# A change to a kernel

A Trainium2 kernel in raw Bass. Each change is traced through the code before it is run; then its result is given, and at the end why.

## The inputs

From the reference program:

~~~python
kernel_name = 'mk_adj_resnorm_d2_adj_r2_12f4eb'
_drawn_inputs = setup_inputs
def setup_inputs(seed: int=0):
    np.random.seed(seed)
    _w = jnp.asarray
    def _rec_inputs():
        import jax
        import jax.numpy as jnp
        _gk = jax.random.key(seed)
        x = -0.0002928 + 1 * jax.random.normal(jax.random.fold_in(_gk, 1), (16, 512, 256), jnp.float32)
        _w = (1.0 + jnp.arange(512, dtype=jnp.float32)) ** (-0.5)
        _w = _w / _w.mean()
        _pij = jnp.clip(0.0078125 * _w[:, None] * _w[None, :], 0.0, 1.0)
        _a = jax.random.uniform(jax.random.fold_in(_gk, 2), (16, 512, 512)) < _pij
        _a = jnp.logical_or(_a, jnp.eye(512, dtype=bool))
        _af = _a.astype(jnp.float32)
        _af = _af * jax.random.uniform(jax.random.fold_in(_gk, 3), (16, 512, 512), jnp.float32, 0.05, 1)
        adj = _af
        return (x, adj)
    x, adj = _rec_inputs()
    def _L0_gnn_setup():
        import jax, jax.numpy as jnp
        import numpy as np
        N = 4096
        F = 256
        C = 256
        key = jax.random.key(seed)
        k1, k2, k3 = jax.random.split(key, 3)
        X = jax.random.normal(k1, (1, N, F), dtype=jnp.float32)
        A = jax.random.uniform(k2, (1, N, N), dtype=jnp.float32)
        kernel = jax.random.normal(k3, (F, C), dtype=jnp.float32) * (1.0 / np.sqrt(F))
        bias = jnp.zeros((C,), dtype=jnp.float32)
        return {'X': X, 'A': A, 'kernel': kernel, 'bias': bias}
    _L0_gnn_all = _L0_gnn_setup()
    _L0_gnn_in = {k: v for k, v in _L0_gnn_all.items() if k in ('kernel', 'bias')}
    del _L0_gnn_all
    def _L1_gnn_setup():
        import jax, jax.numpy as jnp
        import numpy as np
        B, N, DIN, DOUT, K = (4, 1024, 256, 256, 3)
        key = jax.random.key(seed)
        ks = jax.random.split(key, 8)
        X = jax.random.normal(ks[0], (B, N, DIN), dtype=jnp.float32)
        A = jax.random.uniform(ks[1], (B, N, N), dtype=jnp.float32)
        Wv = jax.random.normal(ks[2], (DIN, DOUT), dtype=jnp.float32) * 0.02
        bv = jax.random.normal(ks[3], (DOUT,), dtype=jnp.float32) * 0.02
        aw = jax.random.normal(ks[4], (2 * DOUT, 1), dtype=jnp.float32) * 0.05
        ab = jax.random.normal(ks[5], (1,), dtype=jnp.float32) * 0.05
        Wk = jax.random.normal(ks[6], (K, DIN, DOUT), dtype=jnp.float32) * 0.02
        bk = jax.random.normal(ks[7], (K, DOUT), dtype=jnp.float32) * 0.02
        return {'X': X, 'A': A, 'Wv': Wv, 'bv': bv, 'aw': aw, 'ab': ab, 'Wk': Wk, 'bk': bk}
    _L1_gnn_all = _L1_gnn_setup()
    _L1_gnn_in = {k: v for k, v in _L1_gnn_all.items() if k in ('Wv', 'bv', 'aw', 'ab', 'Wk', 'bk')}
    del _L1_gnn_all
    return {'x': x, 'adj': adj, 'L0_gnn_kernel': _L0_gnn_in['kernel'], 'L0_gnn_bias': _L0_gnn_in['bias'], 'L1_gnn_Wv': _L1_gnn_in['Wv'], 'L1_gnn_bv': _L1_gnn_in['bv'], 'L1_gnn_aw': _L1_gnn_in['aw'], 'L1_gnn_ab': _L1_gnn_in['ab'], 'L1_gnn_Wk': _L1_gnn_in['Wk'], 'L1_gnn_bk': _L1_gnn_in['bk']}
def setup_inputs(seed=0):
    import zlib
    import numpy as np
    out = dict(_drawn_inputs(seed))
    spreads = {'L0_gnn_bias': (0.0, 0.1)}
    factors = {'L1_gnn_Wv': 2.96, 'L1_gnn_bv': 8.0, 'L1_gnn_aw': 3.019}
    for name, (base, spread) in spreads.items():
        noise = np.random.default_rng([zlib.crc32(name.encode()), seed]).standard_normal(out[name].shape)
        drawn = base * np.exp(spread * noise) if base else spread * noise
        out[name] = jnp.asarray(drawn.astype(out[name].dtype))
    for name, factor in factors.items():
        out[name] = (out[name] * factor).astype(out[name].dtype)
    return out
~~~

## The kernel

This version passes the check below. Parts that the changes do not touch are left out, as marked.

~~~python
from contextlib import ExitStack
import concourse.bass as bass
from concourse import mybir
F32 = mybir.dt.float32
F32R = mybir.dt.float32r
ALU = mybir.AluOpType
ACT = mybir.ActivationFunctionType
AX_X = mybir.AxisListType.X
P = 128
SLOPE = 0.2
NORM_EPS = 1e-5
SUM_EPS = 1e-12
def graph_layers(nc, x, adj, adj_t, kern, bias, wv, bv, aw, ab, wk, bk, out):
    G, N, F = x.shape
    NB = N // P
# ... lines 16 to 23 left out
    out_rows = out.rearrange("g (b p) f -> (g b) p f", p=P)
    def graph_of(rows, t):
        return rows[bass.ds(t, NB), :, :].rearrange("b p f -> p b f")
    with ExitStack() as ctx:
        def sb(name, shape, dt=F32):
            return ctx.enter_context(nc.sbuf_tensor(name, shape, dt))
        def sem(name):
            return ctx.enter_context(nc.semaphore(name))
        agg_ps = [ctx.enter_context(nc.psum_tensor(f"agg_ps{f}", [P, N], F32)) for f in range(FB)]
        ring = [ctx.enter_context(nc.psum_tensor(f"ring{i}", [P, 512], F32)) for i in range(NB)]
        turn_ps = [ctx.enter_context(nc.psum_tensor(f"turn_ps{f}", [P, N], F32)) for f in range(FB)]
        target_ps = turn_ps[0]
        def spare_ps(i):
            return agg_ps[i // 2][:, (i % 2) * F:(i % 2 + 1) * F]
        w2s_hi, w2s_lo = sb("w2s_hi", [P, FB, NE], F32R), sb("w2s_lo", [P, FB, NE], F32R)
        w1_hi, w1_lo = sb("w1_hi", [P, FB, F], F32R), sb("w1_lo", [P, FB, F], F32R)
        w0_hi, w0_lo = sb("w0_hi", [P, FB, F], F32R), sb("w0_lo", [P, FB, F], F32R)
        kern_hi, kern_lo = sb("kern_hi", [P, FB, F], F32R), sb("kern_lo", [P, FB, F], F32R)
        bias0 = sb("bias0", [P, F])
        bias1 = sb("bias1", [P, F])
# ... lines 44 to 46 left out
        minus_half = sb("minus_half", [P, NB])
        a_t = [sb(f"a_t{k}", [P, NB, N]) for k in range(2)]
        a_nat = sb("a_nat", [P, NB, N])
        xin = [sb(f"xin{k}", [P, NB, F]) for k in range(2)]
        ah_hi, ah_lo = sb("ah_hi", [P, NB, N], F32R), sb("ah_lo", [P, NB, N], F32R)
        diag = sb("diag", [P, NB, P])
        deg = sb("deg", [P, NB])
        deg1 = sb("deg1", [P, NB])
        dh = [sb(f"dh{k}", [P, NB]) for k in range(2)]
        xd_hi, xd_lo = sb("xd_hi", [P, NB, F], F32R), sb("xd_lo", [P, NB, F], F32R)
        y_hi, y_lo = sb("y_hi", [P, FB, N], F32R), sb("y_lo", [P, FB, N], F32R)
        h0 = sb("h0", [P, NB, F])
        r0 = sb("r0", [P, NB, F])
        x1 = [sb(f"x1_{k}", [P, NB, F]) for k in range(2)]
        x1t_hi, x1t_lo = sb("x1t_hi", [P, FB, N], F32R), sb("x1t_lo", [P, FB, N], F32R)
# ... lines 62 to 64 left out
        u0 = sb("u0", [P, NB, F])
        u1 = sb("u1", [P, NB, F])
        v2_hi, v2_lo = sb("v2_hi", [P, NB, NE], F32R), sb("v2_lo", [P, NB, F], F32R)
        exp_a = sb("exp_a", [P, NB, N])
        exp_b = sb("exp_b", [P, NB, N])
        s_hi, s_lo = sb("s_hi", [P, NB, N], F32R), sb("s_lo", [P, NB, N], F32R)
        row_sum = sb("row_sum", [P, NB])
        row_inv = sb("row_inv", [P, NB])
# ... lines 73 to 79 stand in the diff
        var_eps = [sb(f"var_eps{k}", [P, NB]) for k in range(2)]
        rstd = [sb(f"rstd{k}", [P, NB]) for k in range(2)]
        shift = [sb(f"shift{k}", [P, NB]) for k in range(2)]
        pace = sb("pace", [P, 1])
# ... lines 84 to 89 left out
        bv_rep = exp_b[:, 3, 0:F]
        dots = exp_b[:, 3, F:2 * F]
        bk_rep = h1[:, 0:3, :]
# ... lines 93 to 99 left out
        ld_nat = sem("ld_nat")
        out_free = sem("out_free")
# ... lines 102 to 113 left out
        sv1_done = sem("sv1_done")
# ... lines 115 to 119 left out
        u1_done = sem("u1_done")
        u0_done = sem("u0_done")
        x1_done = sem("x1_done")
        exp_done = sem("exp_done")
# ... lines 124 to 129 stand in the diff
        r0_done = sem("r0_done")
        stat0_done = sem("stat0_done")
        agr0_done = sem("agr0_done")
        eps0_done = sem("eps0_done")
        shift0_done = sem("shift0_done")
# ... lines 135 to 140 left out
        sum_done = sem("sum_done")
        inv_done = sem("inv_done")
        v1_done = sem("v1_done")
        v1_lo_done = sem("v1_lo_done")
        h1_done = sem("h1_done")
        r1_done = sem("r1_done")
        stat1_done = sem("stat1_done")
        agr1_done = sem("agr1_done")
        eps1_done = sem("eps1_done")
        shift1_done = sem("shift1_done")
        deg_done = sem("deg_done")
        deg1_done = sem("deg1_done")
        dh_done = sem("dh_done")
        diag_done = sem("diag_done")
        s_done = sem("s_done")
        low_done = sem("low_done")
        ah_lo_done = sem("ah_lo_done")
        u0_bias_done = sem("u0_bias_done")
        rstd0_done = sem("rstd0_done")
        rstd1_done = sem("rstd1_done")
# ... lines 161 to 164 left out
        def diagonal(tensor, width):
            full = tensor[:, 0, 0:P]
            return bass.AP(full.tensor, full.offset, [list(full.ap[0]), [width + P, NB], [1, P]])
# ... lines 168 to 170 left out
        def _(sp):
            def load_x(t, k):
                sp.dma_start(xin[k][:, :, :], graph_of(x_rows, t)).then_inc(ld_x[k], 16)
            def load_nat(t):
                sp.dma_start(a_nat[:, :, :], graph_of(adj_rows, t)).then_inc(ld_nat, 16)
            def load_at_block(t, k, j):
                sp.dma_start(a_t[k][:, j, :], adj_t_rows[bass.ds(t + j, 1), :, :].rearrange("b p f -> p (b f)"))\
# ... lines 178 to 181 left out
            def store(t):
                sp.wait_ge(out_done, t + 4)
                sp.dma_start(graph_of(out_rows, t), y_out[:, :, :]).then_inc(out_free, 16)
            def ahead(t, k):
                sp.wait_ge(x1_done, t + 4)
                load_x(t + 8, k)
                sp.wait_ge(deg_done, t + 8)
                load_nat(t + 8)
                for j in range(NB):
                    sp.wait_ge(s_done, t + j + 1)
                    load_at_block(t + 8, k, j)
            def load_weights(dst, w, landed):
                sp.dma_start(dst, w.rearrange("(f p) n -> p f n", p=P)).then_inc(landed, 16)
# ... lines 195 to 199 left out
            load_weights(w2s_raw[:, :, 0:F], wk[2], ld_w)
            load_weights(w1_raw, wk[1], ld_w)
            load_weights(w0_raw, wk[0], ld_w)
            sp.wait_ge(deg_done, 4)
# ... lines 204 to 206 left out
            ahead(0, 0)
            with sp.Fori(4, 4 * (G - 4) - 3, 8) as t0:
                for half in range(2):
                    t = t0 + 4 * half
# ... lines 211 to 219 stand in the diff
                for n, (l_hi, l_lo, r_hi, r_lo) in enumerate(terms):
                    pe.matmul(dst[:, 0:r_hi.shape[-1]], l_hi, r_hi, start=(start and n == 0), stop=False)
                    pe.matmul(dst[:, 0:r_lo.shape[-1]], l_hi, r_lo, start=False, stop=False)
                    last = pe.matmul(dst[:, 0:r_hi.shape[-1]], l_lo, r_hi, start=False,
                                     stop=(stop and n == len(terms) - 1))
                return last
            def aggregate(t, between=None, early=False):
                pe.wait_ge(ah_lo_done, t + 4)
                pe.wait_ge(xd_lo_done, t + 4)
                for f in range(FB):
                    if not early:
                        pe.wait_ge(u0_done, t - 8 + FS * (f + 1))
                    cols = slice(f * P, (f + 1) * P)
                    terms = [(xd_hi[:, j, cols], xd_lo[:, j, cols], ah_hi[:, j, :], ah_lo[:, j, :])
                             for j in range(NB)]
                    if f == 0:
                        three_passes(agg_ps[f], terms[:1], stop=False)
                        if between:
                            between()
                        last = three_passes(agg_ps[f], terms[1:], start=False)
                    else:
                        last = three_passes(agg_ps[f], terms)
                    last.then_inc(agg_done, FS)
            def times_kernel(t, first=False):
                pe.wait_ge(y_lo_done, t + 4)
                for i in range(NB):
                    if not first:
                        pe.wait_ge(u1_done, t - 4 + i + 1)
                    rows = slice(i * P, (i + 1) * P)
                    three_passes(ring[i], [(y_hi[:, f, rows], y_lo[:, f, rows], kern_hi[:, f, :], kern_lo[:, f, :])
                                           for f in range(FB)]).then_inc(kern_done, 1)
            def turn_x1(t, k, first=False):
                pe.wait_ge(x1_done, t + 4)
                for f in range(FB):
                    if not first:
                        pe.wait_ge(exp_done if f == 0 else x1t_lo_done, t)
                    for i in range(NB):
                        last = pe.transpose(turn_ps[f][:, i * P:(i + 1) * P], x1[k][:, i, f * P:(f + 1) * P],
                                            ident[:, :])
                    last.then_inc(turn_done, FS)
            def x1_rows(f, i):
                rows = slice(i * P, (i + 1) * P)
                return x1t_hi[:, f, rows], x1t_lo[:, f, rows]
            def times_w2(t, first=False):
                pe.wait_ge(x1t_lo_done, t + 4)
                for i in range(NB):
                    pe.wait_ge(h0_done if first else h1_done, (t + 4 if first else t) - 4 + i + 1)
                    three_passes(ring[i], [(*x1_rows(f, i), w2s_hi[:, f, :], w2s_lo[:, f, :]) for f in range(FB)])\
                        .then_inc(u2_done, 1)
            def times_w1(t):
                for i in range(NB):
                    pe.wait_ge(v2_lo_done, t + i + 1)
                    three_passes(ring[i], [(*x1_rows(f, i), w1_hi[:, f, :], w1_lo[:, f, :]) for f in range(FB)])\
                        .then_inc(uw1_done, 1)
            def times_w0(t, last=False):
                pe.wait_ge(y_lo_done, t + 4 if last else t + 8)
                for i in range(NB):
                    three_passes(spare_ps(i), [(*x1_rows(f, i), w0_hi[:, f, :], w0_lo[:, f, :]) for f in range(FB)])\
                        .then_inc(uw0_done, 1)
            def spread_targets(t):
                pe.wait_ge(score_done, t + 4)
                for i in range(NB):
                    last = pe.transpose(target_ps[:, i * P:(i + 1) * P],
                                        score[:, i, 1:2].to_broadcast([P, P]), ident[:, :])
                last.then_inc(target_done, 4)
            def times_s_v2(t):
                for i in range(NB):
                    pe.wait_ge(h0_done, t + 4 + i + 1)
                    rows = slice(i * P, (i + 1) * P)
                    for j in range(NB):
                        if i == 0:
                            pe.wait_ge(s_lo_done, t + j + 1)
                        done = three_passes(ring[i], [(s_hi[:, j, rows], s_lo[:, j, rows], v2_hi[:, j, :],
                                                       v2_lo[:, j, :])], start=(j == 0), stop=(j == NB - 1))
                    done.then_inc(sv2_done, 1)
            def times_s_v2_by_source(t):
                for j in range(NB):
                    pe.wait_ge(s_lo_done, t + j + 1)
                    for i in range(NB):
                        if j == 0:
                            pe.wait_ge(u1_done, t + i + 1)
                        rows = slice(i * P, (i + 1) * P)
                        done = three_passes(ring[i], [(s_hi[:, j, rows], s_lo[:, j, rows], v2_hi[:, j, :], v2_lo[:, j, :])],
# ... lines 303 to 320 stand in the diff
                if last:
                    times_w0(t, last)
                    times_s_v2_by_source(t)
# ... lines 324 to 339 stand in the diff
                for half in range(2):
                    graph(t0 + 4 * half, 1 - half)
            graph(4 * (G - 1), 1, last=True)
        @block.scalar
        def _(act):
            def high_adj(t, k, first=False):
                act.wait_ge(ld_at[k], loaded_at(k, t))
# ... lines 347 to 355 stand in the diff
                act.wait_ge(ld_x[k], loaded(k, t))
                act.wait_ge(dh_done, t + 4)
                if not first:
                    act.wait_ge(agg_done, t)
                for i in range(NB):
                    act.activation(xd_hi[:, i, :], xin[k][:, i, :], ACT.Copy, scale=dh[k][:, i:i + 1])\
# ... lines 362 to 369 left out
            def high_v2(t):
                for i in range(NB):
                    act.wait_ge(score_done, t + i + 1)
                    act.activation(v2_hi[:, i, 0:F], ring[i][:, 0:F], ACT.Copy).then_inc(v2_hi_done, 1)
            def take_u1(t, i):
                act.wait_ge(uw1_done, t + i + 1)
                act.activation(u1[:, i, :], ring[i][:, 0:F], ACT.Copy).then_inc(u1_done, 1)
# ... lines 377 to 379 left out
            def norm_x1(t, k, i):
                if i == 0:
                    act.wait_ge(shift0_done, t + 4)
                act.activation(x1[k][:, i, :], r0[:, i, :], ACT.Identity, scale=rstd[0][:, i:i + 1],
                               bias=shift[0][:, i:i + 1]).then_inc(x1_done, 1)
            def exps(t, j):
# ... lines 386 to 389 left out
                act.activation(exp_b[:, j, :], target_ps[:, :], ACT.Exp, bias=sj_slope[:, j:j + 1], scale=SLOPE)\
                   .then_inc(exp_done, 1)
            def high_s(t, j):
                act.wait_ge(s_done, t + j + 1)
                act.activation(s_hi[:, j, :], exp_b[:, j, :], ACT.Copy).then_inc(s_hi_done, 1)
# ... lines 395 to 406 stand in the diff
                for j in range(NB - 1):
                    exps(t, j)
                if not last:
                    high_y(t + 4, 0)
# ... lines 411 to 419 stand in the diff
                high_s(t, 3)
                take_u1(t, 3)
                if ahead:
                    row_sums(t + 8)
# ... lines 424 to 426 left out
                if not last:
                    norm_x1(t + 4, 1 - k, 0)
                high_v1(t, 2, 1)
                if not last:
                    norm_x1(t + 4, 1 - k, 1)
                high_v1(t, 3, 1)
                take_u0(t, 0)
                if not last:
                    norm_x1(t + 4, 1 - k, 2)
                take_u0(t, 1)
                if not last:
                    norm_x1(t + 4, 1 - k, 3)
# ... lines 439 to 450 stand in the diff
            high_xd(0, 0, first=True)
            high_y(0, 0)
            row_sums(4)
# ... lines 454 to 461 stand in the diff
                for half in range(2):
                    graph(t0 + 4 * half, 1 - half)
# ... lines 464 to 471 stand in the diff
                for i in range(first_block, first_block + 2):
                    dve.wait_ge(xd_hi_done, t + i + 1)
                    dve.scalar_tensor_tensor(xd_lo[:, i, :], xin[k][:, i, :], dh[k][:, i:i + 1],
                                             xd_hi[:, i, :].bitcast(F32), ALU.mult, ALU.subtract)\
                       .then_inc(xd_lo_done, 1)
            def low_y(t, f):
                dve.wait_ge(y_hi_done, t + FS * (f + 1))
                dve.tensor_tensor(y_lo[:, f, :], agg_ps[f][:, :], y_hi[:, f, :].bitcast(F32), ALU.subtract)\
                   .then_inc(y_lo_done, FS)
            def layer0_out(t, k, i):
                dve.wait_ge(kern_done, t + i + 1)
                dve.scalar_tensor_tensor(h0[:, i, :], ring[i][:, 0:F], dh[k][:, i:i + 1], bias0[:, :],
                                         ALU.mult, ALU.add).then_inc(h0_done, 1)
            def residual0(t, k, i):
                dve.wait_ge(h0_done, t + i + 1)
                dve.scalar_tensor_tensor(r0[:, i, :], h0[:, i, :], 0.0, xin[k][:, i, :],
                                         ALU.max, ALU.add).then_inc(r0_done, 1)
# ... lines 489 to 503 stand in the diff
                    dve.tensor_tensor(x1t_lo[:, f, :], turn_ps[f][:, :], x1t_hi[:, f, :].bitcast(F32), ALU.subtract)\
                       .then_inc(x1t_lo_done, FS)
            def take_v2(t):
                for s in range(NB + 1):
                    if s == NB:
                        source_scores(t)
                    if s < NB:
                        dve.wait_ge(u2_done, t + s + 1)
                        dve.tensor_copy(score[:, s, :], ring[s][:, S_J:S_I + 1]).then_inc(score_done, 1)
                    if s >= 1:
                        i = s - 1
                        dve.wait_ge(v2_hi_done, t + i + 1)
                        dve.tensor_tensor(v2_lo[:, i, :], ring[i][:, 0:F], v2_hi[:, i, 0:F].bitcast(F32),
                                          ALU.subtract).then_inc(v2_lo_done, 1)
            def source_scores(t):
                dve.wait_ge(score_done, t + 4)
                dve.tensor_scalar(sj[:, :], score[:, :, 0], score_bias[:, 0:1], None, ALU.add).then_inc(sj_done, 2)
                dve.tensor_scalar(sj_slope[:, :], score[:, :, 0], score_bias[:, 0:1], SLOPE, ALU.add, ALU.mult)\
# ... lines 522 to 525 left out
            def low_s(t, j):
                dve.wait_ge(s_hi_done, t + j + 1)
                dve.tensor_tensor(s_lo[:, j, :], exp_b[:, j, :], s_hi[:, j, :].bitcast(F32), ALU.subtract)\
                   .then_inc(s_lo_done, 1)
            def sum_rows(t, i):
# ... lines 531 to 539 stand in the diff
                                         ALU.mult, ALU.add).then_inc(v1_done, 1)
            def low_v1(t, i, n):
                dve.wait_ge(v1_hi_done, t + i + n)
                dve.tensor_tensor(v1_lo[:, i:i + n, :], v1[:, i:i + n, :], v1_hi[:, i:i + n, :].bitcast(F32),
                                  ALU.subtract).then_inc(v1_lo_done, n)
            def make_h1(t, i):
                dve.wait_ge(sv1_done, t + i + 1)
# ... lines 547 to 579 stand in the diff
                larger_exp(t, 3)
# ... lines 581 to 590 stand in the diff
                    layer0_out(t + 4, 1 - k, 0)
                low_s(t, 3)
                if not last:
# ... lines 594 to 601 left out
                    sum_rows(t, 0)
                    residual0(t + 4, 1 - k, 3)
                    invert_rows(t, 0)
                    layer0_stats(t + 4, 2)
                    make_v1(t, 0)
                    layer0_stats(t + 4, 3)
                    sum_rows(t, 1)
                    moments(t + 4, 0, stat0_done, agr0_done)
# ... lines 610 to 654 stand in the diff
            dve.tensor_copy(ah_hi[:, :, :], a_t[0][:, :, :]).then_inc(ah_hi_done, 4)
# ... lines 656 to 663 stand in the diff
            dve.wait_ge(diag_done, 4)
            dve.tensor_tensor(diagonal(ah_lo, N), diag[:, :, :], diagonal(ah_hi, N).bitcast(F32), ALU.subtract)\
               .then_inc(ah_lo_done, 4)
# ... lines 667 to 671 left out
            dve.tensor_tensor(kern_lo[:, :, :], kern_raw, kern_hi[:, :, :].bitcast(F32), ALU.subtract)\
# ... lines 673 to 675 left out
            done = 1
            for c in range(2):
                for f in range(FB):
                    dve.tensor_tensor_reduce(dots, wv_raw[:, f, :], aw_rep[:, c, :], 1.0, 0.0, ALU.mult, ALU.add,
                                             w2s_raw[:, f, F + c:F + c + 1]).then_inc(set_dve, 1)
                    done += 1
                    dve.wait_ge(set_dve, done)
                dve.tensor_tensor_reduce(dots, bv_rep, aw_rep[:, c, :], 1.0, 0.0, ALU.mult, ALU.add,
                                         bv_dot[:, c:c + 1]).then_inc(set_dve, 1)
                done += 1
                dve.wait_ge(set_dve, done)
            dve.scalar_tensor_tensor(score_bias[:, :], bv_dot[:, 0:1], ab_rep[:, :], bv_dot[:, 1:2],
                                     ALU.add, ALU.add)
            low_y(0, 0)
            dve.tensor_tensor(bias1[:, :], bk_rep[:, 0, :], bk_rep[:, 1, :], ALU.add)
# ... lines 691 to 693 left out
            done += 1
            low_y(0, 1)
            for s in range(NB + 2):
                if s < NB:
                    layer0_out(0, 0, s)
                if 1 <= s <= NB:
                    residual0(0, 0, s - 1)
                if s >= 2:
# ... lines 702 to 710 stand in the diff
                split = dve.tensor_tensor(lo[:, :, :], raw, hi[:, :, :].bitcast(F32), ALU.subtract)
            split.then_inc(weights_ready, 1)
            low_x1t(0)
            dve.wait_ge(weights_ready, 1)
            graph(0, 0, first=True)
            with dve.Fori(4, 4 * (G - 4) - 3, 8) as t0:
                for half in range(2):
                    graph(t0 + 4 * half, 1 - half)
# ... lines 719 to 727 stand in the diff
                if j == 0:
                    pool.wait_ge(ld_at[k], loaded_at(k, t))
                pool.wait_ge(max_done, t + j + 1)
                pool.tensor_tensor(exp_b[:, j, :], a_t[k][:, j, :], exp_a[:, j, :], ALU.mult).then_inc(s_done, 1)
            def degrees(t, k):
                pool.wait_ge(deg_done, t + 4)
                pool.tensor_tensor(deg1[:, :], deg[:, :], ones4[:, :], ALU.add).then_inc(deg1_done, 4)
                pool.wait_ge(deg1_done, t + 4)
                pool.tensor_tensor(dh[k][:, :], deg1[:, :], minus_half[:, :], ALU.pow).then_inc(dh_done, 4)
            def add_identity(t, k):
                pool.wait_ge(ld_at[k], loaded_at(k, t))
                pool.wait_ge(ah_lo_done, t)
                pool.tensor_tensor(diag[:, :, :], diagonal(a_t[k], N), on_diagonal, ALU.add).then_inc(diag_done, 2)
            def high_diagonal(t, k):
                pool.wait_ge(ah_hi_done, t + 4)
                pool.tensor_tensor(diagonal(ah_hi, N), diagonal(a_t[k], N), on_diagonal, ALU.add)\
                    .then_inc(diag_done, 2)
            def low_adj(t, k, j):
                if j == 0:
# ... lines 747 to 763 stand in the diff
                if not first:
                    root(t - 4, 1, eps1_done, rstd1_done)
                if ahead:
                    degrees(t + 8, k)
# ... lines 768 to 779 stand in the diff
            pool.wait_ge(const_ready, 3)
            pool.affine_select(out=ident[:, :], in_=ident[:, :], compare_op=ALU.not_equal, fill=1.0, base=0,
                               pattern=[[-1, P]], channel_multiplier=1).then_inc(const_ready, 1)
            pool.wait_ge(const_ready, 4)
            pool.memset(y_out[:, 0, 0:1], 0.0).then_inc(out_free, 16)
# ... lines 785 to 787 left out
            high_diagonal(4, 1)
            low_adj(4, 1, 0)
            low_adj(4, 1, 1)
# ... lines 791 to 796 stand in the diff
                for half in range(2):
                    graph(t0 + 4 * half, 1 - half)
# ... lines 799 to 805 stand in the diff
    import numpy as _np
    import concourse.bacc as _bacc
    from concourse import mybir as _mybir
# ... lines 809 to 823 left out
~~~

## The check

Each version is built for the chip and then run in the instruction-level simulator with its race detector on. The run must end, and the outputs must be finite and agree with the reference within bounds. A version can fail by a data race, a semaphore race, a deadlock, NaN or inf, wrong values, a read of memory that it has not written, or a refusal by the build. The simulator fills memory that was never written with NaN and refuses most reads of bytes that still belong to an earlier tile.

## Change 1, to the kernel above

~~~diff
--- before.py
+++ after.py
@@ -73,7 +73,7 @@
         v1 = sb("v1", [P, NB, F])
         v1_hi, v1_lo = sb("v1_hi", [P, NB, F], F32R), sb("v1_lo", [P, NB, F], F32R)
         h1 = sb("h1", [P, NB, F])
-        r1 = sb("r1", [P, NB, F])
+        r1 = [sb(f"r1_{k}", [P, NB, F]) for k in range(2)]
         y_out = sb("y_out", [P, NB, F])
         stats = [sb(f"stats{k}", [P, NB, 6]) for k in range(2)]
         mean_var = [sb(f"mean_var{k}", [P, NB, 2]) for k in range(2)]
@@ -124,6 +124,7 @@
         s_hi_done = sem("s_hi_done")
         v1_hi_done = sem("v1_hi_done")
         out_done = sem("out_done")
+        last_out_done = sem("last_out_done")
         xd_lo_done = sem("xd_lo_done")
         y_lo_done = sem("y_lo_done")
         h0_done = sem("h0_done")
@@ -211,9 +212,14 @@
                     ahead(t, 1 - half)
                     store(t - 4)
             ahead(4 * (G - 3), 1)
-            for g in range(G - 4, G):
+            for g in range(G - 4, G - 1):
                 store(4 * g)
-            sp.wait_ge(out_free, 16 * (G + 1))
+            for half in range(2):
+                blocks = slice(2 * half, 2 * half + 2)
+                sp.wait_ge(out_done, 4 * (G - 1) + half + 1)
+                sp.wait_ge(last_out_done, half + 1)
+                sp.dma_start(graph_of(out_rows, 4 * (G - 1))[:, blocks, :], y_out[:, blocks, :]).then_inc(out_free, 16)
+            sp.wait_ge(out_free, 16 * (G + 2))
         @block.tensor
         def _(pe):
             def three_passes(dst, terms, start=True, stop=True):
@@ -303,18 +309,20 @@
                                             start=(j == 0), stop=(j == NB - 1))
                         if j == NB - 1:
                             done.then_inc(sv2_done, 1)
-            def times_s_v1(t, i, last=False):
-                if i == 0:
-                    pe.wait_ge(v1_lo_done, t + 4)
+            def times_s_v1(t, i, sources=range(NB)):
+                pe.wait_ge(v1_lo_done, t + 4 if NB - 1 in sources else t + 1)
+                pe.wait_ge(v1_done, t + i + 1)
                 rows = slice(i * P, (i + 1) * P)
-                three_passes(ring[i], [(s_hi[:, j, rows], s_lo[:, j, rows], v1_hi[:, j, :], v1_lo[:, j, :])
-                                       for j in range(NB)]).then_inc(sv1_done, 1)
+                done = three_passes(ring[i], [(s_hi[:, j, rows], s_lo[:, j, rows], v1_hi[:, j, :], v1_lo[:, j, :])
+                                              for j in sources], start=0 in sources, stop=NB - 1 in sources)
+                if NB - 1 in sources:
+                    done.then_inc(sv1_done, 1)
             def graph(t, k, first=False, last=False):
                 times_w2(t, first)
-                if first or last:
+                if last:
                     spread_targets(t)
                 else:
-                    aggregate(t + 4, between=lambda: spread_targets(t))
+                    aggregate(t + 4, between=lambda: spread_targets(t), early=first)
                 times_w1(t)
                 if not last:
                     times_kernel(t + 4)
@@ -324,16 +332,18 @@
                 else:
                     times_s_v2(t)
                     times_w0(t)
-                for i in range(NB):
-                    times_s_v1(t, i, last)
+                if last:
+                    for i in range(NB):
+                        times_s_v1(t, i, sources=[0])
+                for i in range(NB):
+                    times_s_v1(t, i, range(1 if last else 0, NB))
                     if i == 1 and not last:
                         turn_x1(t + 4, 1 - k)
             pe.wait_ge(const_ready, 4)
             aggregate(0, early=True)
             pe.wait_ge(kernel_ready, 1)
             times_kernel(0, first=True)
-            pe.wait_ge(y_lo_done, 4)
-            aggregate(4, between=lambda: turn_x1(0, 0, first=True), early=True)
+            turn_x1(0, 0, first=True)
             pe.wait_ge(weights_ready, 1)
             graph(0, 0, first=True)
             with pe.Fori(4, 4 * (G - 2) - 3, 8) as t0:
@@ -347,9 +357,9 @@
                 if not first:
                     act.wait_ge(agg_done, t)
                 act.activation(ah_hi[:, :, :], a_t[k][:, :, :], ACT.Copy).then_inc(ah_hi_done, 4)
-            def row_sums(t):
+            def row_sums(t, blocks=NB):
                 act.wait_ge(ld_nat, t * 4 + 16)
-                for i in range(NB):
+                for i in range(blocks):
                     act.activation(a_nat[:, i, :], a_nat[:, i, :], ACT.Copy, accum_out=deg[:, i:i + 1])\
                        .then_inc(deg_done, 1)
             def high_xd(t, k, first=False):
@@ -395,12 +405,12 @@
             def high_v1(t, i, n):
                 act.wait_ge(v1_done, t + i + n)
                 act.activation(v1_hi[:, i:i + n, :], v1[:, i:i + n, :], ACT.Copy).then_inc(v1_hi_done, n)
-            def norm_out(t, first_block):
+            def norm_out(t, k, first_block, n=2):
+                act.wait_ge(shift1_done, t + (first_block + 2 if n == 1 else 4))
                 if first_block == 0:
-                    act.wait_ge(shift1_done, t + 4)
                     act.wait_ge(out_free, t * 4 + 16)
-                for i in range(first_block, first_block + 2):
-                    act.activation(y_out[:, i, :], r1[:, i, :], ACT.Identity, scale=rstd[1][:, i:i + 1],
+                for i in range(first_block, first_block + n):
+                    act.activation(y_out[:, i, :], r1[k][:, i, :], ACT.Identity, scale=rstd[1][:, i:i + 1],
                                    bias=shift[1][:, i:i + 1]).then_inc(out_done, 1)
             def graph(t, k, first=False, last=False, ahead=True):
                 high_v2(t)
@@ -411,9 +421,9 @@
                 exps(t, NB - 1)
                 if not last:
                     high_y(t + 4, 1)
+                take_u1(t, 0)
                 high_s(t, 0)
                 high_s(t, 1)
-                take_u1(t, 0)
                 take_u1(t, 1)
                 high_s(t, 2)
                 take_u1(t, 2)
@@ -439,12 +449,12 @@
                 take_u0(t, 2)
                 take_u0(t, 3)
                 if not first:
-                    norm_out(t - 4, 0)
+                    norm_out(t - 4, 1 - k, 0)
                 if not last:
                     high_x1t(t + 4)
                 if not first:
-                    norm_out(t - 4, 2)
-            row_sums(0)
+                    norm_out(t - 4, 1 - k, 2)
+            row_sums(0, blocks=2)
             for dst, src in ((aw_rep[:, 0, :], aw[0:F, 0]), (aw_rep[:, 1, :], aw[F:2 * F, 0]), (bv_rep, bv),
                              (bk_rep, bk), (bias0[:, :], bias), (ab_rep[:, :], ab)):
                 act.dma_start(dst, src.partition_broadcast(P)).then_inc(ld_rep, 16)
@@ -454,8 +464,8 @@
             high_y(0, 1)
             high_adj(4, 1)
             high_xd(4, 1)
-            for i in range(NB):
-                norm_x1(0, 0, i)
+            norm_x1(0, 0, 0)
+            norm_x1(0, 0, 1)
             high_x1t(0)
             graph(0, 0, first=True)
             with act.Fori(4, 4 * (G - 4) - 3, 8) as t0:
@@ -464,8 +474,8 @@
             graph(4 * (G - 3), 1)
             graph(4 * (G - 2), 0, ahead=False)
             graph(4 * (G - 1), 1, last=True, ahead=False)
-            norm_out(4 * (G - 1), 0)
-            norm_out(4 * (G - 1), 2)
+            norm_out(4 * (G - 1), 1, 0, n=1)
+            norm_out(4 * (G - 1), 1, 2, n=1)
         @block.vector
         def _(dve):
             def low_xd(t, k, first_block):
@@ -489,15 +499,15 @@
             def layer0_stats(t, i):
                 dve.wait_ge(r0_done, t + i + 1)
                 dve.bn_stats(stats[0][:, i, :], r0[:, i, :]).then_inc(stat0_done, 1)
-            def moments(t, layer, stat_done, agr_done):
-                dve.wait_ge(stat_done, t + 4)
+            def moments(t, layer, stat_done, agr_done, i0=0, n=NB):
+                dve.wait_ge(stat_done, t + i0 + n)
                 dve.memset(pace[:, :], 0.0)
-                for i in range(NB):
+                for i in range(i0, i0 + n):
                     dve.bn_aggr(mean_var[layer][:, i, :], stats[layer][:, i, :]).then_inc(agr_done, 1)
-            def add_eps(t, layer, agr_done, eps_done):
-                dve.wait_ge(agr_done, t + 4)
-                dve.tensor_scalar(var_eps[layer][:, :], mean_var[layer][:, :, 1], NORM_EPS, None, ALU.add)\
-                   .then_inc(eps_done, 4)
+            def add_eps(t, layer, agr_done, eps_done, i0=0, n=NB):
+                dve.wait_ge(agr_done, t + i0 + n)
+                dve.tensor_scalar(var_eps[layer][:, i0:i0 + n], mean_var[layer][:, i0:i0 + n, 1], NORM_EPS, None,
+                                  ALU.add).then_inc(eps_done, n)
             def low_x1t(t):
                 for f in range(FB):
                     dve.wait_ge(x1t_hi_done, t + FS * (f + 1))
@@ -531,9 +541,9 @@
                 dve.wait_ge(sv2_done, t + i + 1)
                 dve.tensor_scalar(row_sum[:, i:i + 1], ring[i][:, F:F + 1], SUM_EPS, None, ALU.add)\
                    .then_inc(sum_done, 1)
-            def invert_rows(t, i):
-                dve.wait_ge(sum_done, t + i + 1)
-                dve.reciprocal(row_inv[:, i:i + 1], row_sum[:, i:i + 1]).then_inc(inv_done, 1)
+            def invert_rows(t, i, n=1):
+                dve.wait_ge(sum_done, t + i + n)
+                dve.reciprocal(row_inv[:, i:i + n], row_sum[:, i:i + n]).then_inc(inv_done, n)
             def make_v1(t, i):
                 dve.wait_ge(inv_done, t + i + 1)
                 dve.scalar_tensor_tensor(v1[:, i, :], ring[i][:, 0:F], row_inv[:, i:i + 1], u1[:, i, :],
@@ -547,33 +557,36 @@
                 dve.wait_ge(u0_bias_done, t + i + 1)
                 dve.scalar_tensor_tensor(h1[:, i, :], ring[i][:, 0:F], row_inv[:, i:i + 1], u0[:, i, :],
                                          ALU.mult, ALU.add).then_inc(h1_done, 1)
-            def layer1_out(t, k):
-                dve.wait_ge(h1_done, t + 4)
-                dve.scalar_tensor_tensor(r1[:, :, :], h1[:, :, :], 0.0, x1[k][:, :, :], ALU.max, ALU.add)\
-                   .then_inc(r1_done, 4)
-            def layer1_out_block(t, k, i):
-                dve.wait_ge(h1_done, t + i + 1)
-                dve.scalar_tensor_tensor(r1[:, i, :], h1[:, i, :], 0.0, x1[k][:, i, :], ALU.max, ALU.add)\
-                   .then_inc(r1_done, 1)
-            def layer1_stats(t, i, n=2):
-                if i == 0 or n == 1:
-                    dve.wait_ge(r1_done, t + 4 if n == 2 else t + i + 1)
-                for m in range(i, i + n):
-                    dve.bn_stats(stats[1][:, m, :], r1[:, m, :]).then_inc(stat1_done, 1)
-            def shift_by(t, layer, rstd_done, shift_done):
-                dve.wait_ge(rstd_done, t + 4)
-                dve.scalar_tensor_tensor(shift[layer][:, :], mean_var[layer][:, :, 0], -1.0, rstd[layer][:, :],
-                                         ALU.mult, ALU.mult).then_inc(shift_done, 4)
+            def layer1_out(t, k, i, n=1):
+                dve.wait_ge(h1_done, t + i + n)
+                dve.scalar_tensor_tensor(r1[k][:, i:i + n, :], h1[:, i:i + n, :], 0.0, x1[k][:, i:i + n, :],
+                                         ALU.max, ALU.add).then_inc(r1_done, n)
+            def layer1_stats(t, k, i):
+                dve.wait_ge(r1_done, t + i + 1)
+                dve.bn_stats(stats[1][:, i, :], r1[k][:, i, :]).then_inc(stat1_done, 1)
+            def shift_by(t, layer, rstd_done, shift_done, i0=0, n=NB):
+                dve.wait_ge(rstd_done, t + i0 + n)
+                dve.scalar_tensor_tensor(shift[layer][:, i0:i0 + n], mean_var[layer][:, i0:i0 + n, 0], -1.0,
+                                         rstd[layer][:, i0:i0 + n], ALU.mult, ALU.mult).then_inc(shift_done, n)
+            def norm_block(dst, src, layer, i):
+                return dve.tensor_scalar(dst[:, i, :], src[:, i, :], rstd[layer][:, i:i + 1],
+                                         shift[layer][:, i:i + 1], ALU.mult, ALU.add)
+            def low_adj(t, k, j):
+                dve.wait_ge(diag_done, t + 4)
+                dve.tensor_tensor(ah_lo[:, j, :], a_t[k][:, j, :], ah_hi[:, j, :].bitcast(F32), ALU.subtract)\
+                   .then_inc(low_done, 1)
             def graph(t, k, first=False, last=False, ahead=True):
                 take_v2(t)
                 if not first:
-                    layer1_out(t - 4, 1 - k)
+                    layer1_out(t - 4, 1 - k, 2, n=2)
+                    layer1_stats(t - 4, 1 - k, 1)
                 larger_exp(t, 0)
                 if not first:
-                    layer1_stats(t - 4, 0)
+                    layer1_stats(t - 4, 1 - k, 2)
+                    layer1_stats(t - 4, 1 - k, 3)
                 larger_exp(t, 1)
                 if not first:
-                    layer1_stats(t - 4, 2)
+                    moments(t - 4, 1, stat1_done, agr1_done)
                 larger_exp(t, 2)
                 if not last:
                     low_y(t + 4, 0)
@@ -581,10 +594,8 @@
                 if not last:
                     low_y(t + 4, 1)
                 if not first:
-                    moments(t - 4, 1, stat1_done, agr1_done)
+                    add_eps(t - 4, 1, agr1_done, eps1_done)
                 low_s(t, 0)
-                if not first:
-                    add_eps(t - 4, 1, agr1_done, eps1_done)
                 low_s(t, 1)
                 low_s(t, 2)
                 if not last:
@@ -610,45 +621,53 @@
                     invert_rows(t, 1)
                     add_eps(t + 4, 0, agr0_done, eps0_done)
                     make_v1(t, 1)
+                    sum_rows(t, 2)
+                    invert_rows(t, 2)
+                    make_v1(t, 2)
+                    shift_by(t + 4, 0, rstd0_done, shift0_done)
+                    sum_rows(t, 3)
+                    invert_rows(t, 3)
+                    make_v1(t, 3)
+                    low_v1(t, 2, 1)
+                    low_v1(t, 3, 1)
                 else:
-                    for i in range(2):
+                    for i in range(NB):
                         sum_rows(t, i)
-                        invert_rows(t, i)
-                        make_v1(t, i)
-                sum_rows(t, 2)
-                invert_rows(t, 2)
-                make_v1(t, 2)
-                if not last:
-                    shift_by(t + 4, 0, rstd0_done, shift0_done)
-                low_v1(t, 0, 2)
-                sum_rows(t, 3)
-                invert_rows(t, 3)
-                make_v1(t, 3)
-                low_v1(t, 2, 1)
-                low_v1(t, 3, 1)
+                    invert_rows(t, 0, n=NB)
+                    make_v1(t, 0)
+                    make_v1(t, 1)
+                    low_v1(t, 0, 1)
+                    make_v1(t, 2)
+                    make_v1(t, 3)
+                    low_v1(t, 1, 1)
+                    low_v1(t, 2, 2)
                 if not first:
                     shift_by(t - 4, 1, rstd1_done, shift1_done)
                 if ahead:
                     low_xd(t + 8, k, 0)
                     low_xd(t + 8, k, 2)
-                make_h1(t, 0)
-                make_h1(t, 1)
                 if last:
-                    dve.wait_ge(out_done, t)
-                    layer1_out_block(t, k, 0)
-                    layer1_stats(t, 0, 1)
-                    layer1_out_block(t, k, 1)
+                    for s in range(NB + 2):
+                        if s >= 2:
+                            layer1_stats(t, k, s - 2)
+                        if s < NB:
+                            make_h1(t, s)
+                        if 1 <= s <= NB:
+                            layer1_out(t, k, s - 1)
+                        if s in (3, 5):
+                            moments(t, 1, stat1_done, agr1_done, s - 3, 2)
+                            add_eps(t, 1, agr1_done, eps1_done, s - 3, 2)
                 else:
+                    make_h1(t, 0)
+                    if ahead:
+                        low_adj(t + 8, k, NB - 1)
+                    make_h1(t, 1)
+                    layer1_out(t, k, 0)
+                    layer1_stats(t, k, 0)
                     low_x1t(t + 4)
-                make_h1(t, 2)
-                if last:
-                    layer1_stats(t, 1, 1)
-                    layer1_out_block(t, k, 2)
-                    layer1_stats(t, 2, 1)
-                make_h1(t, 3)
-                if last:
-                    layer1_out_block(t, k, 3)
-                    layer1_stats(t, 3, 1)
+                    make_h1(t, 2)
+                    layer1_out(t, k, 1)
+                    make_h1(t, 3)
             dve.memset(v2_hi[:, :, F:F + 1].bitcast(F32), 1.0)
             dve.memset(v2_hi[:, :, F + 1:F + 2].bitcast(F32), 0.0)
             dve.wait_ge(ld_at[0], loaded_at(0, 0))
@@ -656,8 +675,12 @@
             dve.wait_ge(const_ready, 4)
             dve.tensor_tensor(diag[:, :, :], diagonal(a_t[0], N), on_diagonal, ALU.add).then_inc(diag_done, 2)
             dve.wait_ge(ah_hi_done, 4)
-            dve.tensor_tensor(ah_lo[:, :, :], a_t[0][:, :, :], ah_hi[:, :, :].bitcast(F32), ALU.subtract)\
-               .then_inc(low_done, 4)
+            for half in (slice(0, 2), slice(2, 4)):
+                dve.tensor_tensor(ah_lo[:, half, :], a_t[0][:, half, :], ah_hi[:, half, :].bitcast(F32),
+                                  ALU.subtract).then_inc(low_done, 2)
+                if half.start == 0:
+                    dve.wait_ge(ld_nat, 16)
+                    dve.tensor_reduce(deg[:, 2:4], a_nat[:, 2:4, :], AX_X, ALU.add).then_inc(deg_done, 2)
             dve.wait_ge(diag_done, 2)
             dve.wait_ge(low_done, 4)
             dve.tensor_copy(diagonal(ah_hi, N), diag[:, :, :]).then_inc(diag_done, 2)
@@ -702,9 +725,12 @@
                     layer0_stats(0, s - 2)
             moments(0, 0, stat0_done, agr0_done)
             add_eps(0, 0, agr0_done, eps0_done)
+            shift_by(0, 0, rstd0_done, shift0_done)
+            dve.wait_ge(shift0_done, 4)
+            norm_block(x1[0], r0, 0, 2).then_inc(x1_done, 1)
+            norm_block(x1[0], r0, 0, 3).then_inc(x1_done, 1)
             low_xd(4, 1, 0)
             low_xd(4, 1, 2)
-            shift_by(0, 0, rstd0_done, shift0_done)
             dve.wait_ge(set_dve, done)
             dve.tensor_tensor(bias1[:, :], bias1[:, :], bk_rep[:, 2, :], ALU.add)
             for lo, raw, hi in ((w2s_lo, w2s_raw, w2s_hi), (w1_lo, w1_raw, w1_hi), (w0_lo, w0_raw, w0_hi)):
@@ -719,9 +745,11 @@
             graph(4 * (G - 3), 1)
             graph(4 * (G - 2), 0, ahead=False)
             graph(4 * (G - 1), 1, last=True, ahead=False)
-            moments(4 * (G - 1), 1, stat1_done, agr1_done)
-            add_eps(4 * (G - 1), 1, agr1_done, eps1_done)
-            shift_by(4 * (G - 1), 1, rstd1_done, shift1_done)
+            for i in (0, 2):
+                shift_by(4 * (G - 1), 1, rstd1_done, shift1_done, i, 2)
+                dve.wait_ge(out_free, 4 * 4 * (G - 1) + 16)
+                dve.wait_ge(shift1_done, 4 * (G - 1) + i + 2)
+                norm_block(y_out, r1[1], 1, i + 1).then_inc(last_out_done, 1)
         @block.gpsimd
         def _(pool):
             def make_s(t, k, j):
@@ -747,17 +775,21 @@
                     pool.wait_ge(diag_done, t + 4)
                 pool.tensor_tensor(ah_lo[:, j, :], a_t[k][:, j, :], ah_hi[:, j, :].bitcast(F32), ALU.subtract)\
                     .then_inc(low_done, 1)
-                if j == NB - 1:
-                    pool.wait_ge(low_done, t + 4)
-                    pool.tensor_tensor(diagonal(ah_lo, N), diag[:, :, :], diagonal(ah_hi, N).bitcast(F32),
-                                       ALU.subtract).then_inc(ah_lo_done, 4)
+            def low_diagonal(t):
+                pool.wait_ge(low_done, t + 4)
+                pool.tensor_tensor(diagonal(ah_lo, N), diag[:, :, :], diagonal(ah_hi, N).bitcast(F32),
+                                   ALU.subtract).then_inc(ah_lo_done, 4)
             def add_bias(t, i):
                 pool.wait_ge(u0_done, t + i + 1)
                 pool.tensor_tensor(u0[:, i, :], u0[:, i, :], bias1[:, :], ALU.add).then_inc(u0_bias_done, 1)
-            def root(t, layer, eps_done, rstd_done):
-                pool.wait_ge(eps_done, t + 4)
-                pool.tensor_tensor(rstd[layer][:, :], var_eps[layer][:, :], minus_half[:, :], ALU.pow)\
-                    .then_inc(rstd_done, 4)
+            def root(t, layer, eps_done, rstd_done, i=0, n=NB):
+                pool.wait_ge(eps_done, t + i + n)
+                pool.tensor_tensor(rstd[layer][:, i:i + n], var_eps[layer][:, i:i + n], minus_half[:, 0:n], ALU.pow)\
+                    .then_inc(rstd_done, n)
+            def low_v1(t, i, n):
+                pool.wait_ge(v1_hi_done, t + i + n)
+                pool.tensor_tensor(v1_lo[:, i:i + n, :], v1[:, i:i + n, :], v1_hi[:, i:i + n, :].bitcast(F32),
+                                   ALU.subtract).then_inc(v1_lo_done, n)
             def graph(t, k, first=False, last=False, ahead=True):
                 for j in range(NB):
                     make_s(t, k, j)
@@ -768,12 +800,15 @@
                     add_identity(t + 8, k)
                 if not last:
                     root(t + 4, 0, eps0_done, rstd0_done)
+                    low_v1(t, 0, 2)
                 if ahead:
                     high_diagonal(t + 8, k)
                 for i in range(NB):
                     add_bias(t, i)
-                    if ahead:
+                    if ahead and i < NB - 1:
                         low_adj(t + 8, k, i)
+                if ahead:
+                    low_diagonal(t + 8)
             pool.memset(ident[:, :], 0.0).then_inc(const_ready, 1)
             pool.memset(ones4[:, :], 1.0).then_inc(const_ready, 1)
             pool.memset(minus_half[:, :], -0.5).then_inc(const_ready, 1)
@@ -791,6 +826,7 @@
             root(0, 0, eps0_done, rstd0_done)
             low_adj(4, 1, 2)
             low_adj(4, 1, 3)
+            low_diagonal(4)
             pool.wait_ge(weights_ready, 1)
             graph(0, 0, first=True)
             with pool.Fori(4, 4 * (G - 4) - 3, 8) as t0:
@@ -799,7 +835,9 @@
             graph(4 * (G - 3), 1)
             graph(4 * (G - 2), 0, ahead=False)
             graph(4 * (G - 1), 1, last=True, ahead=False)
-            root(4 * (G - 1), 1, eps1_done, rstd1_done)
+            pool.wait_ge(out_done, 4 * (G - 1))
+            root(4 * (G - 1), 1, eps1_done, rstd1_done, 0, 2)
+            root(4 * (G - 1), 1, eps1_done, rstd1_done, 2, 2)
 _NAMES = ['x', 'adj', 'L0_gnn_kernel', 'L0_gnn_bias', 'L1_gnn_Wv', 'L1_gnn_bv', 'L1_gnn_aw', 'L1_gnn_ab',
           'L1_gnn_Wk', 'L1_gnn_bk']
 def kernel(**inputs):
~~~

### Trace

1. Hunks in order.
 - `r1` becomes two buffers, 4 KiB more per partition. New semaphore `last_out_done`.
 - SP stores the last graph as two DMAs. The final wait becomes 16*(G+2).
 - PE: `times_s_v1` gains `sources` and a `v1_done` wait. Graph 0 now runs `aggregate(4)` inside `graph`, and `turn_x1(0)` stands alone.
 - ACT: `row_sums(0)` does two blocks; `norm_out` takes k and n; `take_u1(t, 0)` moves ahead of `high_s`; `norm_x1(0)` covers blocks 0 and 1.
 - DVE: ranged `moments`, `add_eps`, `shift_by`; `layer1_out` per block; `low_adj` for block 3; half of `deg` for graph 0; x1 blocks 2 and 3 of graph 0; y_out blocks 1 and 3 of the last graph.
 - Pool: `low_diagonal` split off, `low_v1(t, 0, 2)` added, ranged `root` at the end.

2. Space. The printed large tiles total about 184 KiB after the change, against about 208 KiB usable; some small declarations are left out. PSUM is unchanged at 2+4+2 = 8 banks. Nothing printed suggests an overflow.

3. Does `out_free` count right? G = 16. The Pool memset gives 16. The SP loop stores graphs 0 to 11, since t reaches 48; then 12, 13, 14; then two halves. The total is 16 + 15*16 + 2*16 = 288 = 16*18. ACT's last wait is 60*4+16 = 256, and DVE's is the same: the memset plus 15 stores. The first half-store cannot add early: it needs `out_done` 61 and `last_out_done` 1, both after those waits have passed. DVE's second wait for 256 is already met by then. The final wait needs every increment, so two DMAs in flight on one semaphore cannot satisfy it early.

4. Last-graph output. ACT writes blocks 0 and 2 (`out_done` 61, 62), DVE blocks 1 and 3 (`last_out_done` 1, 2). Half 0 stores 0:2 after 61 and 1; half 1 stores 2:4 after 62 and 2. All four blocks have a writer before the read, and later writes touch other blocks.

5. May `rstd[1]` be overwritten while ACT still runs `norm_out(56)`? Pool has `pool.wait_ge(out_done, 4 * (G - 1))`, i.e. 60, which is graph 14's fourth block. `shift[1]` follows through `rstd1_done` 62. `var_eps[1]` is rewritten after `shift_by(56)`, which waited for Pool's root. These are ordered.

6. The wait `dve.wait_ge(out_done, t)` was removed with `layer1_out_block`. It guarded r1 against ACT. Graph 15 writes `r1[1]`, while `norm_out(56, 0)` reads `r1[0]`. In general, `layer1_out(t, k, 0)` overwrites what `norm_out(t-8, k)` read in ACT graph t-4. DVE passed `v2_hi_done` of graph t, which ACT, a strict FIFO engine, issues afterwards. For r1, the doubling replaces the wait.

7. Layer-1 counts in steady state. The end of graph t does `layer1_out` 0 (r1_done t+1), stats 0 (stat1_done t+1), `layer1_out` 1 (t+2). The next graph does blocks 2..3 (t+4), stats 1, 2, 3, then moments waiting for t+4. `x1[1-k]` is read there before `norm_x1(t+4, 1-k)`, which needs a `shift0_done` issued later by DVE. In the last graph: s=2 stats 0; s=3 stats 1, then moments for 62; s=4 stats 2; s=5 stats 3, then moments for 64. Each r1 is made one step before its stats. No self-wait arises.

8. Graph 0 on PE. The old `pe.wait_ge(y_lo_done, 4)` before `aggregate(4)` is gone. Could `agg_ps` be overwritten while DVE reads it? `times_kernel(0)` waits `y_lo_done` 4 earlier on the PE queue, so no. `early=first` skips only a u0 wait for a graph that does not exist. `spread_targets(0)` overwrites `turn_ps[0]` after `times_w2` waited `x1t_lo_done` 4. `times_w0(0)` waits 8 before reusing `agg_ps`.

9. Could `turn_x1(0)` now block PE for ever? It needs `x1_done` 4: two from ACT, two from DVE, after `shift0_done` 4, from Pool `root(0)`. ACT's `high_xd(4, 1)` before that waits `agg_done` 4, which `aggregate(0)` gives. DVE moved `shift_by` before `low_xd(4)`, and Pool's root depends on `add_eps(0)` before both. No printed edge needs `aggregate(4)`. Some prologue lines are left out.

10. `deg` for graph 0. ACT gives 2 and DVE's `tensor_reduce` 2. Could ACT's next `row_sums(4)` supply the missing two? It waits `ld_nat` 32, and the SP loads `a_nat` for graph 4 behind `sp.wait_ge(deg_done, 4)`. The block columns are disjoint, and the output [P, 2] matches the input reduced along X.

11. `low_adj` block 3 on DVE. It waits `diag_done` t+12. Pool gives that after `ah_hi_done`, and the ACT copy waited `agg_done` t+8, so PE has left `ah_lo`; `add_identity` had waited for the a_t load. DVE stands after `make_h1(0)`, whose `add_bias(0)` follows `high_diagonal` on Pool, so the wait is satisfiable. `low_diagonal` waits `low_done` t+12: three from Pool, one from DVE, none from a later graph because Pool stops there. Its wait comes after all four `add_bias`, so no cycle forms.
 - The SP reload of a_t block 3 waits `s_done` of graph t+8, behind DVE's later `max_done`.

12. v1 split between Pool and DVE. Non-last: Pool 2 plus DVE 1+1 reach t+4, and PE waits for t+4. Overwriting v1 in the next graph needs `sv2_done`, which PE issues after that wait, so Pool's reads are over. Pool sits after `root(t+4, 0)`, the one that DVE's `shift_by` needs, and `high_v1` does not need Pool's `low_v1`.

13. Last-graph ring banks. The first pass writes `ring[i]` after `pe.wait_ge(v1_done, t + i + 1)`, so `make_v1(i)` has finished its read; `v1_lo_done` 61 covers source 0, and `low_v1(t, 0, 1)` is DVE's only candidate. The second pass waits 64 and uses start=False on four separate banks. The Trainium skill's PSUM page says `first_mm` clears bits only in its own bank's quadrants, so the open groups do not disturb each other. `make_h1(i)` waits for `sv1_done` from the second pass.

14. Does `take_u1(t, 0)` ahead of `high_s` deadlock? It needs `times_w1(t)`, right after `aggregate(t+4)`, which ACT already awaited in `high_y(t+4, 1)`; in the last graph, after `spread_targets`. Neither needs `high_s(t)`.

15. Weighing: counts, reuse guards and queue orders all close in the printed lines. The riskiest new access is DVE's `ah_lo` block 3 write, closed by `dve.wait_ge(diag_done, t + 4)`. Next is Pool's last root, closed by its `out_done` wait. The forecast is a pass, with residual doubt about the unseen prologue lines.

Verdict before the run: it passes the check (chance of passing: 88 in 100).

### Result

The version passed the check.

## Why change 1 passed

A near version failed with a data race:

~~~text
PsumBankConflict: PSUM bank conflict (core 0): PE WRITE(ring2) and the earlier DVE READ(ring2) both use PSUM bank 4, partitions 0-31, and nothing orders them: the earlier instruction is DVE instruction #1256 and engine PE is only synchronized with DVE instructions through #1255.
[cut]
~~~

From that version to this one:

~~~diff
--- before.py
+++ after.py
@@ -312,4 +312,5 @@
             def times_s_v1(t, i, sources=range(NB)):
                 pe.wait_ge(v1_lo_done, t + 4 if NB - 1 in sources else t + 1)
+                pe.wait_ge(v1_done, t + i + 1)
                 rows = slice(i * P, (i + 1) * P)
                 done = three_passes(ring[i], [(s_hi[:, j, rows], s_lo[:, j, rows], v1_hi[:, j, :], v1_lo[:, j, :])
@@ -835,4 +836,5 @@
             graph(4 * (G - 2), 0, ahead=False)
             graph(4 * (G - 1), 1, last=True, ahead=False)
+            pool.wait_ge(out_done, 4 * (G - 1))
             root(4 * (G - 1), 1, eps1_done, rstd1_done, 0, 2)
             root(4 * (G - 1), 1, eps1_done, rstd1_done, 2, 2)
~~~

The riskiest spot is the last graph. By its `v1_lo_done` wait alone, `times_s_v1(t, i, sources=[0])` could start all four rings at t + 1, earlier than the old wait for t + 4.

On DVE the order is `make_v1(t, 0)`, `make_v1(t, 1)`, `low_v1(t, 0, 1)`, `make_v1(t, 2)`. So t + 1 covers DVE only through `low_v1(t, 0, 1)`, while `make_v1(t, 2)` and `make_v1(t, 3)` have still to read `ring[2]` and `ring[3]`. `pe.wait_ge(v1_done, t + i + 1)` holds PE until `make_v1(t, i)` has finished that read.

The near version lacks this line. It also lacks Pool's `out_done` wait, which guards `rstd[1]` in SBUF and not a PSUM bank, so the message does not concern it. The message names PE WRITE(ring2) against DVE READ(ring2) in bank 4 (two `agg_ps` banks, then ring0 to ring2), with DVE #1256 unordered and PE synchronized through #1255. By the code order those are most likely `make_v1(t, 2)` and `low_v1(t, 0, 1)`.

The deciding rule, from the message and the Trainium skill's PSUM page, is that two engines touching one bank and quadrant must be ordered by a wait. In the old kernel, and still in graphs that are not last, waiting for `v1_lo_done` t + 4 came after every `make_v1`.

On a chip. No chip run of this version is shown, and a pass in the simulator leaves that open.

The trace in hindsight. The forecast was right. Step 13 decided it: it paired the first-pass write of `ring[i]` with the read in `make_v1(i)` and named the `v1_done` wait, exactly the line whose absence the near version's message exposes. Step 15 ranked the `ah_lo` block 3 write as the riskiest access, but the run that failed points to the ring banks. Recounted: 288 = 16*18, 256 for the last `out_free` wait, and about 184 KiB of printed tiles all hold. Steps 2 and 9 rested partly on left-out lines; the pass settles their doubts about space and a prologue hang for the simulated build.

To carry over. When a change lets a matmul pass start on a partial count, check for every PSUM bank it writes that the new wait still covers the last read of that bank by another engine, since the old, fuller count may have covered it incidentally.
